# A change to a kernel

A Trainium2 kernel in raw Bass. Each change is traced through the code before it is run; then its result is given, and at the end why.

## The inputs

From the reference program:

~~~python
kernel_name = 'mk_gnn_resnorm_d2_gnn_r8_f81ab7'
~~~

The reference program's inputs, by name, type and shape:

~~~text
x: float32 [6250, 256]
src: int32 [106250]
dst: int32 [106250]
edge_weight: float32 [106250]
edge_weight_n2: float32 [106250]
L0_gnn_batch_ptr: int32 [65]
L0_gnn_W_rel: float32 [256, 256]
L0_gnn_b_rel: float32 [256]
L0_gnn_W_root: float32 [256, 256]
L0_gnn_ln1_w: float32 [256]
L0_gnn_ln1_b: float32 [256]
L0_gnn_W1: float32 [256, 256]
L0_gnn_b1: float32 [256]
L0_gnn_ln2_w: float32 [256]
L0_gnn_ln2_b: float32 [256]
L0_gnn_W2: float32 [256, 256]
L0_gnn_b2: float32 [256]
L1_gnn_gamma: float32 [256]
L1_gnn_beta: float32 [256]
L1_gnn_W_in: float32 [256, 256]
L1_gnn_b_in: float32 [256]
L1_gnn_W_out: float32 [256, 256]
L1_gnn_b_out: float32 [256]
L1_gnn_W_x2i: float32 [512, 512]
L1_gnn_b_x2i: float32 [512]
L1_gnn_W_h2h: float32 [256, 512]
~~~

## The kernel

This version passes the check below. Parts that the changes do not touch are left out, as marked.

~~~python
import concourse.bass as bass
from concourse import mybir
from contextlib import ExitStack
F32 = mybir.dt.float32
I32 = mybir.dt.int32
ALU = mybir.AluOpType
ACT = mybir.ActivationFunctionType
AX = mybir.AxisListType
ENG = mybir.EngineType
N = 6250
E = 106250
D = 256
P = 128
EPS = 1e-5
NB = -(-N // P)
NP = NB * P
LAST = N - (NB - 1) * P
UN = 8
NC = -(-E // (P * 2 * UN)) * 2 * UN
NS = -(-(NC + NB - 1) // (2 * UN)) * 2 * UN
IT = NS // (2 * UN)
TJ = -(-(NS + 12) // P)
TW = TJ * P
# ... lines 24 to 31 stand in the diff
    ctx = ExitStack()
    with ctx:
        def sb(name, shape, dt=F32):
            return ctx.enter_context(nc.sbuf_tensor(name, shape, dt))
        sems = []
        def sem(name):
            s = ctx.enter_context(nc.semaphore(name))
            sems.append(s)
            return s
        y_dram = nc.dram_tensor("y_nodes", (NP, D), F32, kind="Internal").ap()
        part_dram = nc.dram_tensor("gate_parts", (NP, 2 * D), F32, kind="Internal").ap()
        list_dram = {k: nc.dram_tensor(f"{k}_list", (P * NS, F), I32, kind="Internal").ap() for k in ("dst", "src")}
# ... lines 44 to 62 stand in the diff
        blk_i = sb("blk_i", [P, BW], I32)
        blk_f = sb("blk_f", [P, BW])
        blk_n = sb("blk_n", [P, BW])
        t_i = sb("t_i", [P, TJ], I32)
        t_f = sb("t_f", [P, TJ])
        ones = sb("ones", [P, P])
        ident = sb("ident", [P, P])
        ltri = sb("ltri", [P, P])
        cnt = sb("cnt", [P, BW])
        off = {k: sb(f"off_{k}", [P, BW]) for k in ("dst", "src")}
        tw = sb("tw", [P, 12, BW])
        twi = sb("twi", [P, BW], I32)
        ge = sb("ge", [P, TJ, NB - 1])
        bad = sb("bad", [P, 1])
        flag = sb("flag", [P, 1])
        flag_i = sb("flag_i", [P, 1], I32)
# ... lines 79 to 82 left out
        b1row = acc_a[:, 20 * D:21 * D]
        st_row = sb("st_row", [P, 2, D])
        gb = sb("gb", [P, 2, KT])
        stc = sb("stc", [P, 2, KT])
        bio = sb("bio", [P, 2, KT])
        brl = sb("brl", [P, KT])
# ... lines 89 to 95 stand in the diff
        stats = sb("stats", [P, KT, NB, 6])
        fst = sb("fst", [P, KT, 2])
        epsc = sb("epsc", [P, 1])
        mhalf = sb("mhalf", [P, 1])
        st6 = sb("st6", [P, 6, 6])
        mv = sb("mv", [P, 6, 2])
        rsd = sb("rsd", [P, 12])
        wk = acc_b[:, :]
        src_i = wk[:, 0:NC].bitcast(I32)
        dst_i = wk[:, NC:2 * NC].bitcast(I32)
        dnx_i = wk[:, 2 * NC:3 * NC].bitcast(I32)
        w_f = wk[:, 3 * NC:4 * NC]
        w2_f = wk[:, 4 * NC:5 * NC]
        src_rec = wk[:, 5 * NC:8 * NC].bitcast(I32).rearrange("p (c f) -> p c f", f=F)
        blk = {"dst": wk[:, 8 * NC:9 * NC], "src": wk[:, 9 * NC:10 * NC]}
# ... lines 111 to 116 stand in the diff
        wx = raw[:, 5 * 512:9 * 512].rearrange("p (t n) -> p t n", t=2 * KT)
# ... lines 118 to 134 stand in the diff
        s_wt = sem("weights_loaded")
        s_io = sem("iotas_made")
        s_cst = sem("constants_made")
        s_dve = sem("vector_chain")
        s_dead = sem("dead_lists_written")
        s_cnt = sem("counts_ready")
        s_tot = sem("totals_ready")
        s_tr = sem("tables_to_transpose")
        s_trd = sem("tables_transposed")
# ... lines 144 to 149 stand in the diff
        s_stg = {k: sem(f"{k}_scatter_staged") for k in ("dst", "src")}
        s_sct = {k: [sem(f"{k}_scattered{h}") for h in range(2)] for k in ("dst", "src")}
        s_rel = {k: sem(f"{k}_list_loaded") for k in ("dst", "src")}
        s_fw = sem("fused_weights_in_psum")
# ... lines 154 to 165 stand in the diff
        s_ve = sem("variance_shifted")
        d = {n: sem(n) for n in (
            "xs_loaded0", "xs_loaded1", "agg_scaled", "agg_transposed", "aggT_copied", "z1_ready", "z1_stats",
            "z1_std", "z1_norm", "r1_relu", "r1_transposed", "rT_copied", "z2_ready", "z2_stats", "z2_std",
            "o_stats", "o_std", "y_ready", "y_stored0", "y_stored1", "y_transposed", "y_statted", "rc_ready",
# ... lines 171 to 179 left out
        def wait_apart(eng, s, val):
            eng.wait_ge(s, val)
            eng.sem_inc(s_apart[eng.engine], 1)
        def tiles(eng, body):
            body(0)
# ... lines 185 to 195 stand in the diff
            sp.dma_start(xs[:, 0, :], a["x"][0:P, :]).then_inc(d["xs_loaded0"], 16)
            sp.dma_start(xT[:, 0, :].rearrange("p (t n) -> p t n", t=KT), a["xT"][:, :, 0:P]).then_inc(d["xs_loaded0"], 16)
        def tile_loads_r(sp, t, h):
            sp.wait_ge(d["o_stats"], t - 1)
            sp.dma_start(xs[:, h, :], a["x"][bass.ds(t * P, P), :]).then_inc(d[f"xs_loaded{h}"], 16)
            sp.dma_start(xT[:, h, :].rearrange("p (t n) -> p t n", t=KT),
                         a["xT"][:, :, bass.ds(t * P, P)]).then_inc(d[f"xs_loaded{h}"], 16)
        def y_store(sp, t, h):
            sp.wait_ge(d["y_ready"], t + 1)
            sp.dma_start(y_dram[bass.ds(t * P, P), :], yo[:, h, :]).then_inc(d[f"y_stored{h}"], 16)
        def p_load(sp, t):
            sp.dma_start(p_y, y_dram[bass.ds(t * P, P), :]).then_inc(d["p_y_loaded"], 16)
        def p_store(sp, t):
            sp.wait_ge(d["p_out_ready"], t + 2)
            sp.dma_start(part_dram[bass.ds(t * P, P), :], p_out).then_inc(d["p_out_stored"], 16)
            sp.wait_ge(d["p_out_stored"], 16 * t + 16)
            sp.sem_inc(d["p_out_free"], 1)
        def f_load(sp, t, q):
            sp.dma_start(yt[:, q, :], y_dram[bass.ds(t * P, P), :]).then_inc(d[f"f_loaded{q}"], 16)
            sp.dma_start(part[:, q, :], part_dram[bass.ds(t * P, P), :]).then_inc(d[f"f_loaded{q}"], 16)
        def out_store(sp, t, h):
            sp.wait_ge(d["f_out"], t + 1)
            sp.dma_start(out[bass.ds(t * P, P), :], fo[:, h, :]).then_inc(d[f"out_stored{h}"], 16)
        @block.sync
        def _(sp):
            for t, v in ((dst_i, a["dst_pc"]), (dnx_i, a["dnx_pc"]), (src_i, a["src_pc"]), (w_f, a["w_pc"]), (w2_f, a["w2_pc"])):
                sp.dma_start(t, v).then_inc(s_in, 16)
# ... lines 223 to 234 stand in the diff
                reload_list(sp, "dst")
            tile_loads(sp, 0)
            def pair(i):
                for h in (1, 0):
                    t = 2 * i + (2 - h)
                    tile_loads_r(sp, t, h)
# ... lines 241 to 250 stand in the diff
                p_load(sp, t + 1)
                p_store(sp, t)
            p_store(sp, NB - 1)
            sp.wait_ge(s_add, C_ADD + 3 * NS)
            for t in range(4):
# ... lines 256 to 263 left out
            with sp.Fori(0, (NB - 1) // 4 - 1) as i:
# ... lines 265 to 270 left out
        def scatter_pool(pool, k):
            src = lists()[k][0]
            pool.wait_ge(s_dead, 32)
            pool.wait_ge(s_pos[k], 1)
            def body(i):
                for h in range(2):
                    c = 2 * UN * i + UN * h
                    ge_(pool, s_sct[k][h], 16 * UN * i)
                    nc.gpsimd.tensor_copy(sc_s[:, h, :, :], src[:, bass.ds(c, UN), :]).then_inc(s_stg[k], 1)
                    nc.gpsimd.tensor_copy(pos_s[:, h, :], pos_i[:, bass.ds(c, UN)]).then_inc(s_stg[k], 1)
                    wait_apart(pool, s_stg[k], 4 * i + 2 * h + 2)
                    for j in range(UN):
                        nc.gpsimd.indirect_dma_start(
                            out=list_dram[k], out_offset=bass.IndirectOffsetOnAxis(ap=pos_s[:, h, j:j + 1], axis=0),
                            in_=sc_s[:, h, j, :], in_offset=None).then_inc(s_sct[k][h], 16)
            body(0)
            with pool.Fori(1, NC // (2 * UN)) as i:
                body(i)
        def gather_pool(pool, table, phase):
# ... lines 290 to 296 stand in the diff
                            in_offset=bass.IndirectOffsetOnAxis(ap=rec_s[:, h, j, 0:1], axis=0),
                        ).then_inc(s_gat[UN * h + j], 16)
        @block.gpsimd
        def _(pool):
# ... lines 301 to 312 stand in the diff
            nc.gpsimd.affine_select(out=ident[:, :], in_=ident[:, :], compare_op=ALU.not_equal, fill=1.0, base=0,
# ... lines 314 to 320 stand in the diff
            nc.gpsimd.memset(one3[0:1, :], 0.0)
            nc.gpsimd.memset(epsc[:, :], EPS)
            nc.gpsimd.memset(mhalf[:, :], -0.5).then_inc(s_cst, 1)
            pool.wait_ge(s_flag, 1)
            uns = pool.value_load(flag_i[0:1, 0:1], min_val=0, max_val=1)
            with pool.If(uns > 0):
                scatter_pool(pool, "dst")
            gather_pool(pool, a["x"], 0)
            scatter_pool(pool, "src")
# ... lines 330 to 334 left out
            def h_tile(t, q):
                pool.wait_ge(d[f"f_loaded{q}"], 8 * (t - q) + 32)
                nc.gpsimd.tensor_tensor(hh[:, q, :], yt[:, q, :], st_row[:, 0, :], ALU.mult).then_inc(s_hm, 1)
                pool.wait_ge(s_hm, t + 1)
                nc.gpsimd.tensor_tensor(hh[:, q, :], hh[:, q, :], st_row[:, 1, :], ALU.add).then_inc(d["h_ready"], 1)
            def rstd(t, h):
                pool.wait_ge(d["f_stats"], t + 3)
                nc.gpsimd.tensor_tensor(rsd[:, 4 + h:5 + h], mv[:, h, 1:2], epsc[:, :], ALU.add).then_inc(s_ve, 1)
# ... lines 343 to 353 left out
            with pool.Fori(0, (NB - 1) // 4 - 1) as i:
# ... lines 355 to 357 left out
        def scale_act(act, phase, first=0, end=IT, extra=None):
            with act.Fori(first, end) as i:
                for s in range(2 * UN):
                    t = 2 * UN * i + s
                    act.wait_ge(s_gat[s], 16 * (IT * phase) + 16 * i + 16)
                    act.wait_ge(s_mm, phase * NS + t + 1)
                    nc.scalar.activation(msg[:, s % RING, 0:D + 1], g_row[:, s, :], ACT.Copy,
                                         scale=rec_s[:, s // UN, s % UN, 2:3].bitcast(F32)).then_inc(s_msg, 1)
                    if extra is not None:
                        extra(i, s)
        @block.scalar
        def _(act):
            raw_loads = [
# ... lines 371 to 379 left out
                (gb[:, 0, :], a["gamma"]), (gb[:, 1, :], a["beta"]), (bx[0:1, :], a["b_x2i"]),
# ... lines 381 to 386 left out
            def a_tile(t, h):
                act.wait_ge(d["rc_ready"], t + 1)
                act.wait_ge(d["agg_transposed"], t + 1)
                nc.scalar.activation(aggS[:, h, :], acc_a[:, bass.ds(t * AW, D)], ACT.Copy,
                                     scale=rsd[:, h:h + 1]).then_inc(d["agg_scaled"], 1)
                act.wait_ge(d["agg_transposed"], t + 3)
# ... lines 393 to 412 left out
            b_tile(NB - 1, 0)
            act.wait_ge(d["bn_stats_ready"], 1)
            nc.scalar.activation(rsd[:, 8:8 + KT], fst[:, :, 1], ACT.Sqrt, bias=epsc[:, 0:1]).then_inc(d["bn_std"], 1)
            act.wait_ge(s_gdt, 1)
# ... lines 417 to 423 stand in the diff
                if s == 6:
                    act.wait_ge(d["p_transposed"], t + 2)
                    act.wait_ge(d["p_product"], t + 1)
                    nc.scalar.copy(p_yT, ps[4][:, 0:D])
# ... lines 428 to 433 left out
            scale_act(act, 2, NB, IT)
            def s_tile(t, h):
                ge_(act, d["f_transposed"], t - 1)
                nc.scalar.copy(s2S[:, h, :], acc_b[:, bass.ds(t * AW, D)]).then_inc(d["s2_staged"], 1)
# ... lines 438 to 446 left out
            act.wait_ge(s_add, C_ADD + 3 * NS)
# ... lines 448 to 458 left out
            with act.Fori(1, (NB - 1) // 2 - 1) as i:
                pair(i)
            pair((NB - 1) // 2 - 1)
            g_tile(NB - 1, 0)
        def steps_pe(pe, phase, first=0, end=IT, extra=None):
# ... lines 464 to 473 stand in the diff
        @block.tensor
        def _(pe):
            pe.wait_ge(s_cst, 1)
            def totals(n):
                pe.wait_ge(s_cnt, n + 1)
                nc.tensor.matmul(ps[6][:, 0:BW], ones[:, :], cnt[:, :], start=True, stop=True)
                nc.tensor.matmul(ps[6][:, 64:64 + BW], ltri[:, :], cnt[:, :], start=True, stop=True).then_inc(s_tot, 1)
                if n == 0:
                    pe.wait_ge(s_flt, 1)
# ... lines 483 to 488 stand in the diff
            for lhs, k0 in ((wrel, 0), (wroot, 1)):
                for m in range(KT):
                    for k in range(KT):
                        last = nc.tensor.matmul(ps[k0][:, m * D:(m + 1) * D], lhs[:, k, m * P:(m + 1) * P], w1T[:, k, :],
                                                start=(k == 0), stop=(k == KT - 1))
                last.then_inc(s_fw, 1)
            for k in range(KT):
                last = nc.tensor.matmul(ps[2][:, 0:D], brb[:, k, :], w1T[:, k, :], start=(k == 0), stop=(k == KT - 1))
            last.then_inc(s_fw, 1)
            n = 1
            for q, lhs in enumerate((winT, woutT)):
                for m in range(KT):
# ... lines 501 to 503 left out
                    for k in range(KT):
                        last = nc.tensor.matmul(ps[bank][:, :], lhs[:, k, m * P:(m + 1) * P], wx[:, q * KT + k, :],
                                                start=(k == 0), stop=(k == KT - 1))
                    last.then_inc(s_fw, 1)
# ... lines 508 to 510 left out
            nc.tensor.matmul(ps[5][0:3, :], one3[0:1, :], bx[0:1, :], start=False, stop=True).then_inc(s_fw, 1)
# ... lines 512 to 514 left out
            def a_tile(t, h):
                pe.wait_ge(d["agg_scaled"], t + 1)
                pe.wait_ge(d["aggT_copied"], t + 1)
                for k in range(KT):
                    last = nc.tensor.transpose(ps[0][:, k * P:(k + 1) * P], aggS[:, h, k * P:(k + 1) * P], ident[:, :])
                last.then_inc(d["agg_transposed"], 1)
# ... lines 521 to 525 left out
                for k in range(KT):
                    last = nc.tensor.matmul(ps[1][:, 0:D], aggT[:, h, k * P:(k + 1) * P], wP[:, k, :], start=False, stop=(k == KT - 1))
                last.then_inc(d["z1_ready"], 1)
            def b_tile(t, h):
                pe.wait_ge(d["r1_relu"], t + 1)
                pe.wait_ge(d["rT_copied"], t)
                for k in range(KT):
                    last = nc.tensor.transpose(ps[2][:, k * P:(k + 1) * P], u1[:, h, k * P:(k + 1) * P], ident[:, :])
                last.then_inc(d["r1_transposed"], 1)
                pe.wait_ge(d["rT_copied"], t + 1)
                pe.wait_ge(d["z2_stats"], t)
                for k in range(KT):
                    last = nc.tensor.matmul(ps[3][:, 0:D], rT[:, h, k * P:(k + 1) * P], w2T[:, k, :], start=(k == 0), stop=(k == KT - 1))
                last.then_inc(d["z2_ready"], 1)
                pe.wait_ge(d["y_ready"], t + 1)
                pe.wait_ge(d["y_statted"], t)
                for k in range(KT):
                    last = nc.tensor.transpose(ps[4][:, k * P:(k + 1) * P], yo[:, h, k * P:(k + 1) * P], ident[:, :])
                last.then_inc(d["y_transposed"], 1)
# ... lines 545 to 552 left out
            for q in range(2):
                for k in range(KT):
                    last = nc.tensor.matmul(ps[5][:, q * D + k * P:q * D + (k + 1) * P], spread[q][:, k, :], ident[:, :],
                                            start=True, stop=True)
            n = 0
            for q, wt in enumerate((b1w, b2w, wh)):
                for k in range(KT):
                    last = nc.tensor.matmul(ps[6][0:3, :], sel3[:, 2 + q, k, :], wt[:, k, :], start=(n == 0), stop=(n == 3 * KT - 1))
                    n += 1
            last.then_inc(d["bn_rows_in_psum"], 1)
            pe.wait_ge(s_gdt, 1)
            steps_pe(pe, 1)
            def p_pe(t, s):
                if s == 4:
# ... lines 567 to 569 left out
                    for q, v in enumerate((p_y, p_s1)):
                        for k in range(KT):
                            last = nc.tensor.transpose(ps[4][:, (q * KT + k) * P:(q * KT + k + 1) * P],
                                                       v[:, k * P:(k + 1) * P], ident[:, :])
                    last.then_inc(d["p_transposed"], 1)
                for n, (lhs, wt, k) in enumerate([(l, w, k) for l, w in ((p_yT, wh), (p_s1T, b1w)) for k in range(KT)]):
                    if s == 8 + n:
# ... lines 577 to 579 left out
                        last = nc.tensor.matmul(ps[5][:, :], lhs[:, k * P:(k + 1) * P], wt[:, k, :],
                                                start=(n == 0), stop=(n == 2 * KT - 1))
                        if n == 2 * KT - 1:
                            last.then_inc(d["p_product"], 1)
            steps_pe(pe, 2, 0, NB, p_pe)
            steps_pe(pe, 2, NB, IT)
            def c_tile(t, h):
# ... lines 587 to 590 left out
                for k in range(KT):
                    nc.tensor.transpose(ps[h][:, k * P:(k + 1) * P], s2S[:, h, k * P:(k + 1) * P], ident[:, :])
                nc.tensor.transpose(ps[6 + h][0:3, 0:P], rs3s[:, h, :], ident[:, :]).then_inc(d["f_transposed"], 1)
            def m_tile(t, h, q):
                pe.wait_ge(d[f"f_loaded{q}"], 8 * (t - q) + 32)
                pe.wait_ge(d["gates_ready"], t + 1)
                nc.tensor.matmul(ps[2 + h][:, :], ident[:, :], part[:, q, :], start=True, stop=False)
# ... lines 598 to 608 left out
            with pe.Fori(1, (NB - 1) // 4) as i:
# ... lines 610 to 612 left out
        def _(dve):
            v = nc.vector
            chain = [0, 0]
            def link(ins, apart=False):
                chain[0] += 1
                ins.then_inc(s_dve, 1)
                if apart:
                    wait_apart(dve, s_dve, chain[1] + chain[0])
                else:
                    dve.wait_ge(s_dve, chain[1] + chain[0])
            class looped:
                def __init__(self, n, per):
                    self.n, self.per = n, per
                def start(self, i):
                    self.at = chain[0]
                    chain[1] = i * self.per
                def end(self):
# ... lines 630 to 636 stand in the diff
                dve.sem_inc(s, c)
            dve.wait_ge(s_cst, 1)
            v.tensor_copy(node_f[:, :], node_i[:, :])
            v.tensor_copy(blk_f[:, :], blk_i[:, :])
            v.tensor_copy(t_f[:, :], t_i[:, :])
            v.memset(cnt[:, :], 0.0)
            v.memset(off["dst"][:, :], 0.0)
            v.memset(off["src"][:, :], 0.0)
            v.memset(stp[:, :], 0.0)
            v.memset(tw[:, :, :], 0.0)
            v.memset(rank_p, 0.0)
            link(v.memset(one3[0:1, 2:3], 1.0))
            link(v.tensor_scalar(blk_n[:, :], blk_f[:, :], float(P), None, ALU.mult))
            dve.wait_ge(s_in, 80)
# ... lines 651 to 657 stand in the diff
            def counts(k):
                lp = looped(NB, 1)
                with dve.Fori(0, NB) as b:
                    lp.start(b)
                    link(v.tensor_scalar(mask, blk[k], blk_f[:, bass.ds(b, 1)], None, ALU.is_equal, ALU.add,
                                         accum_out=cnt[:, bass.ds(b, 1)]))
                    lp.end()
# ... lines 665 to 668 left out
            def step_tables(k, n):
                T = lambda q: tw[:, q, :]
                tot, nsA, ns, inc, first, D_, E_, fc, lc, tmp = (T(q) for q in range(10))
                link(v.tensor_copy(tot, ps[6][:, 0:BW]))
                link(v.tensor_scalar(tmp, tot, 127.0, None, ALU.add))
                shifted(nsA, tmp)
                if k == "dst":
                    link(v.tensor_tensor_scan(E_, tot, tot, 0.0, ALU.add, ALU.max))
# ... lines 677 to 682 left out
                    link(v.scalar_tensor_tensor(ns, ns, 1.0, tmp, ALU.add, ALU.mult))
                    link(v.tensor_tensor(tmp, nsA, ns, ALU.subtract))
                    link(v.scalar_tensor_tensor(ns, tmp, flag[:, 0:1], ns, ALU.mult, ALU.add))
                else:
                    link(v.tensor_copy(ns, nsA))
                link(v.tensor_tensor_scan(inc, ns, ns, 0.0, ALU.add, ALU.max))
                link(v.tensor_tensor(first, inc, ns, ALU.subtract))
                link(v.scalar_tensor_tensor(off[k][:, 0:BW], first, float(P), ps[6][:, 64:64 + BW], ALU.mult, ALU.add))
                gt = ge[:, :, :]
                link(v.tensor_tensor(gt, t_f[:, :].unsqueeze(2).broadcast_to((P, TJ, NB - 1)),
                                     inc[:, 0:NB - 1].unsqueeze(1).broadcast_to((P, TJ, NB - 1)), ALU.is_ge))
                link(v.tensor_reduce(stp[:, TJ:2 * TJ], gt, AX.X, ALU.add))
                if k == "dst":
                    link(v.tensor_tensor(D_, fc, first, ALU.subtract))
                    link(v.scalar_tensor_tensor(tmp, D_, flag[:, 0:1], D_, ALU.mult, ALU.subtract))
                    link(v.tensor_tensor(lc[:, 0:NB - 1], tmp[:, 0:NB - 1], tmp[:, 1:NB], ALU.subtract))
                    link(v.tensor_tensor(gt, gt, lc[:, 0:NB - 1].unsqueeze(1).broadcast_to((P, TJ, NB - 1)), ALU.mult))
                    link(v.tensor_reduce(stp[:, 0:TJ], gt, AX.X, ALU.add))
                    link(v.tensor_tensor(stp[:, 0:TJ], stp[:, 0:TJ], t_f[:, :], ALU.add))
# ... lines 702 to 714 stand in the diff
                link(v.copy_predicated(rank_p, mask.bitcast(I32), scan))
            def positions(k):
                link(v.tensor_scalar(scan, rank_p, 1.0, None, ALU.subtract))
                link(v.tensor_copy(shr, scan))
                mi = mask.bitcast(I32)
                link(v.tensor_single_scalar(mi, shr, P - 1, ALU.bitwise_and))
                link(v.tensor_single_scalar(shr, shr, 7, ALU.arith_shift_right))
                link(v.scalar_tensor_tensor(pos_i, mi, float(NS), shr, ALU.mult, ALU.add))
                dve.sem_inc(s_pos[k], 1)
            records("dst", dst_i, src_i, w_f)
# ... lines 725 to 727 left out
            counts("dst")
# ... lines 729 to 732 left out
            step_tables("dst", 0)
            records("src", src_i, dst_i, w2_f)
            dve.wait_ge(s_wt, 16 * 20)
            for k in range(KT):
                v.tensor_scalar(brb[:, k, :], ones[:, :], brl[:, k:k + 1], None, ALU.mult)
# ... lines 738 to 744 left out
            v.tensor_tensor(cb[:, :], ps[2][:, 0:D], b1row, ALU.add).then_inc(s_fwc, 1)
# ... lines 746 to 750 left out
            v.memset(acc_a[:, :], 0.0).then_inc(s_az, 1)
            counts("src")
            dve.sem_inc(s_cnt, 1)
            dve.wait_ge(s_tot, 3)
            step_tables("src", 1)
# ... lines 756 to 758 left out
            with dve.If(uns > 0):
                lp = looped(NB, 3)
                with dve.Fori(0, NB) as b:
                    lp.start(b)
                    rank_block("dst", b)
                    lp.end()
                positions("dst")
                dve.wait_ge(s_rel["dst"], 16)
                used = chain[0] - keep
            with dve.If(uns < 1):
                dve.sem_inc(s_dve, used)
            dve.wait_ge(s_dve, chain[0])
            def load_table(k, at, top):
# ... lines 772 to 820 stand in the diff
                link(v.scalar_tensor_tensor(z, z, mv[:, q, 0:1], w, ALU.subtract, ALU.mult))
                return v.scalar_tensor_tensor(o, z, rsd[:, rs:rs + 1], b, ALU.mult, ALU.add)
            def count_tile(t, h):
                ge_(dve, d["agg_scaled"], t)
                link(v.tensor_scalar(rsd[:, h:h + 1], acc_a[:, bass.ds(t * AW + D + 1, 1)], 1.0, None, ALU.max))
                v.reciprocal(rsd[:, h:h + 1], rsd[:, h:h + 1]).then_inc(d["rc_ready"], 1)
            def a_tile(t, h):
                count_tile(t, h)
                dve.wait_ge(d["z1_ready"], t + 3)
                link(v.tensor_tensor(zs1, ps[1][:, 0:D], cb[:, :], ALU.add))
# ... lines 831 to 835 left out
            def b_tile(t, h):
                dve.wait_ge(d["z2_ready"], t + 3)
                link(v.tensor_tensor(zs2, ps[3][:, 0:D], rows[:, 4, :], ALU.add))
# ... lines 839 to 842 left out
                link(v.scalar_tensor_tensor(zs2, zs2, 0.0, xs[:, h, :], ALU.max, ALU.add))
# ... lines 844 to 848 left out
                v.tensor_scalar(yo[:, h, :], zs2, mv[:, 4 + h, 0:1], rsd[:, 6 + h:7 + h], ALU.subtract, ALU.mult).then_inc(d["y_ready"], 1)
            def y_stats(t, last):
                dve.wait_ge(d["y_transposed"], t + 1)
                m = LAST if last else P
                for k in range(KT):
                    ins = v.bn_stats(stats[:, k, bass.ds(t, 1), :].rearrange("p o c -> p (o c)"), ps[4][:, k * P:k * P + m])
                ins.then_inc(d["y_statted"], 1)
            PER = 2 * (1 + 2 + 2 + 2 + 3 + 1 + 1 + 1)
# ... lines 857 to 863 left out
            lp = looped((NB - 1) // 2 - 1, PER)
            with dve.Fori(1, (NB - 1) // 2) as i:
                lp.start(i - 1)
                pair(i)
                lp.end()
# ... lines 869 to 871 left out
            for k in range(KT):
                ins = v.bn_aggr(fst[:, k, :], stats[:, k, :, :].rearrange("p b c -> p (b c)"))
            ins.then_inc(d["bn_stats_ready"], 1)
            dve.wait_ge(d["bn_std"], 1)
            link(v.reciprocal(rsd[:, 8:8 + KT], rsd[:, 8:8 + KT]))
            link(v.tensor_tensor(stc[:, 0, :], rsd[:, 8:8 + KT], gb[:, 0, :], ALU.mult))
            link(v.tensor_tensor(stc[:, 1, :], fst[:, :, 0], stc[:, 0, :], ALU.mult))
# ... lines 879 to 881 left out
            for q in range(2):
                for k in range(KT):
                    ins = v.tensor_scalar(spread[q][:, k, :], ones[:, :], stc[:, q, k:k + 1], None, ALU.mult)
            ins.then_inc(d["bn_cols"], 1)
            dve.wait_ge(d["bn_rows_in_psum"], 1)
            v.tensor_copy(st_row[:, :, :].rearrange("p q n -> p (q n)"), ps[5][:, :]).then_inc(d["bn_rows_copied"], 1)
            v.tensor_tensor(r3[:, :], r3[:, :], ps[6][0:3, :], ALU.add)
            for wt in (b1w, b2w, wh):
                for k in range(KT):
                    v.tensor_scalar(wt[:, k, :], wt[:, k, :], stc[:, 0, k:k + 1], None, ALU.mult)
            v.memset(acc_a[:, :], 0.0)
            for h in range(2):
                dve.wait_ge(s_sct["src"][h], 16 * NC // 2)
            dve.wait_ge(s_stg["src"], 2 * NC // UN)
            v.memset(acc_b[:, :], 0.0)
            dve.wait_ge(d["y_stored0"], 16 * ((NB + 1) // 2))
# ... lines 898 to 906 stand in the diff
            def s_tile(t, h):
                ge_(dve, d["f_transposed"], t - 1)
                v.tensor_copy(rs3s[:, h, :], rs3[:, bass.ds(t, 1), :].rearrange("p o c -> p (o c)")).then_inc(d["rs3_staged"], 1)
            def c_tile(t, h):
# ... lines 911 to 913 left out
            def o_tile(t, h, q):
# ... lines 915 to 918 left out
                link(v.tensor_tensor(dd, dd, g_, ALU.mult))
                link(v.tensor_tensor(oo[:, h, :], n_, yt[:, q, :], ALU.add))
                link(v.tensor_tensor(oo[:, h, :], oo[:, h, :], dd, ALU.add))
                link(v.bn_stats(st6[:, h, :], oo[:, h, :]), True)
                v.bn_aggr(mv[:, h, :], st6[:, h, :]).then_inc(d["f_stats"], 1)
            def n_tile(t, h):
                dve.wait_ge(d["f_rstd"], t + 1)
                ge_(dve, d[f"out_stored{h}"], 8 * t - (8 if h else 0))
                v.tensor_scalar(fo[:, h, :], oo[:, h, :], mv[:, h, 0:1], rsd[:, 6 + h:7 + h], ALU.subtract, ALU.mult).then_inc(d["f_out"], 1)
# ... lines 928 to 942 left out
            lp = looped((NB - 1) // 4 - 2, 20)
            with dve.Fori(1, (NB - 1) // 4 - 1) as i:
                lp.start(i - 1)
                four(i)
                lp.end()
# ... lines 948 to 951 left out
def kernel(**inputs):
# ... lines 953 to 956 left out
    def edges(v, fill, shift=0):
        full = np.full(NC * P + 1, fill, v.dtype)
        full[:E] = v
        return np.ascontiguousarray(full[shift:shift + NC * P].reshape(NC, P).T)
# ... lines 961 to 966 left out
    arrays = {
        "x": x, "xT": np.ascontiguousarray(x.T.reshape(KT, P, NP).transpose(1, 0, 2)),
        "src_pc": edges(g["src"], NP - 1), "dst_pc": edges(g["dst"], NP - 1), "dnx_pc": edges(g["dst"], NP - 1, 1),
# ... lines 970 to 981 left out
    ins = {k: nc.dram_tensor(k, v.shape, mybir.dt.from_np(v.dtype), kind="ExternalInput").ap() for k, v in arrays.items()}
    out = nc.dram_tensor("out", (N, D), F32, kind="ExternalOutput").ap()
    build(nc, ins, out)
    r = run_bass_kernel_spmd(nc, [arrays], core_ids=[0])
    return r.results[0]["out"]
~~~

## The check

Each version is built for the chip and then run in the instruction-level simulator with its race detector on. The run must end, and the outputs must be finite and agree with the reference within bounds. A version can fail by a data race, a semaphore race, a deadlock, NaN or inf, wrong values, a read of memory that it has not written, or a refusal by the build. The simulator fills memory that was never written with NaN and refuses most reads of bytes that still belong to an earlier tile. The race detector takes semaphore waits and drains, with what follows from them, as order. Queue order serves between TensorE's matmuls and transposes, except in the row-tile case below; on another engine it does not order a compute instruction's write after an earlier compute instruction's read, whatever the distance. It also counts as data races, when nothing orders them, two engines on one PSUM bank and 32-partition quadrant, reads included; two matmuls from different row tiles of one tiling mode into one bank and quadrant; and two Pool instructions in which different Q7 cores both read or both write the same 16 partitions, the cores being counted from each operand's start partition. A wait on an engine's compute instruction covers its earlier compute instructions. Most reads of SBUF or PSUM bytes last written under another tensor's name are refused, padding included.

## Change 1, to the kernel above

~~~diff
--- before.py
+++ after.py
@@ -24,8 +24,12 @@
 F = 3
 AW = D + 2
 KT = D // P
+RING = 4
+HOTS = 8
+LAG = 6
 AHEAD = 12
-RING = 4
+SG = 4
+NR = NS + 16
 BW = 56
 assert BW >= IT >= NB
 def build(nc, a, out):
@@ -44,19 +48,22 @@
         steps_dram = {k: nc.dram_tensor(f"{k}_steps", (2 * TJ, P), I32, kind="Internal").ap() for k in ("dst", "src")}
         acc_a = sb("acc_a", [P, NB * AW])
         acc_b = sb("acc_b", [P, NB * AW])
-        rec = {"dst": sb("rec_dst", [P, NS, F], I32), "src": sb("rec_src", [P, NS, F], I32)}
+        rec_a = sb("rec_a", [P, NR, F], I32)
+        rec_b = sb("rec_b", [P, NR, F], I32)
         gath = sb("gath", [P, 2 * UN * (D + 1)])
         g_row = gath[:, :].rearrange("p (s d) -> p s d", d=D + 1)
         msg = sb("msg", [P, RING, AW])
-        oneh = sb("oneh", [P, RING, P])
+        oneh = sb("oneh", [P, HOTS, P])
         rec_s = sb("rec_s", [P, 2, UN, F], I32)
         ranks = sb("ranks", [P, 2 * NC])
         rank_p = ranks[:, 0:NC]
         pos_i = ranks[:, NC:2 * NC].bitcast(I32)
         pos_s = sb("pos_s", [P, 2, UN], I32)
         sc_s = sb("sc_s", [P, 2, UN, F], I32)
-        tab = {k: sb(f"tab_{k}", [1, 2 * TW], I32) for k in ("dst", "src")}
+        tab = {"dst": sb("tab_dst", [1, 2 * TW], I32),
+               "src": sb("tab_src", [1, TW], I32)}
         stp = sb("stp", [P, 16])
+        step_n = sb("step_n", [P, TW])
         stp_i = sb("stp_i", [2 * TJ, P], I32)
         node_i = sb("node_i", [P, P], I32)
         node_f = sb("node_f", [P, P])
@@ -89,7 +96,6 @@
         brb = sb("brb", [P, KT, P])
         sel3 = sb("sel3", [P, 5, KT, 3])
         one3 = sb("one3", [1, 3])
-        bx = sb("bx", [1, 2 * D])
         r3 = sb("r3", [3, 2 * D])
         rs3 = sb("rs3", [P, NB, 3])
         rs3s = sb("rs3s", [P, 2, 3])
@@ -111,6 +117,7 @@
         mask = wk[:, 10 * NC:11 * NC]
         scan = wk[:, 11 * NC:12 * NC]
         shr = wk[:, 12 * NC:13 * NC].bitcast(I32)
+        bx = wk[0:1, 13 * NC:13 * NC + 2 * D]
         raw = acc_a[:, 0:20 * D]
         wrel, wroot, w1T = (raw[:, k * 512:(k + 1) * 512].rearrange("p (t n) -> p t n", t=KT) for k in range(3))
         winT, woutT = (raw[:, (3 + k) * 512:(4 + k) * 512].rearrange("p (t n) -> p t n", t=KT) for k in range(2))
@@ -118,17 +125,18 @@
         gd = gath[:, 0:16 * D].rearrange("p (s d) -> p s d", d=D)
         xs, xT, aggS, aggT, u1, rT, yo = (gd[:, 2 * k:2 * k + 2, :] for k in range(7))
         zs1, zs2 = gd[:, 14, :], gd[:, 15, :]
-        rd = rec["dst"][:, :, :].rearrange("p c f -> p (c f)").bitcast(F32)[:, 0:10 * D].rearrange("p (s d) -> p s d", d=D)
+        rd = rec_b[:, :, :].rearrange("p c f -> p (c f)").bitcast(F32)[:, 0:10 * D].rearrange("p (s d) -> p s d", d=D)
         p_y, p_s1, p_yT, p_s1T = (rd[:, k, :] for k in range(4))
         p_out = rd[:, 4:6, :].rearrange("p s d -> p (s d)")
         yt, hh = (gd[:, 4 * k:4 * k + 4, :] for k in range(2))
         part = gd[:, 8:16, :].rearrange("p (s g) d -> p s (g d)", g=2)
         gn = ranks[:, 0:4 * D].rearrange("p (s d) -> p s d", d=D)
         s2S = ranks[:, 4 * D:6 * D].rearrange("p (s d) -> p s d", d=D)
-        rs = rec["src"][:, :, :].rearrange("p c f -> p (c f)").bitcast(F32)[:, 0:10 * D].rearrange("p (s d) -> p s d", d=D)
+        rs = rec_a[:, :, :].rearrange("p c f -> p (c f)").bitcast(F32)[:, 0:10 * D].rearrange("p (s d) -> p s d", d=D)
         s2T, oo, fo = (rs[:, 2 * k:2 * k + 2, :] for k in range(3))
         dd = rs[:, 6, :]
         r3T = oneh[0:3, 0:2, :]
+        spr = gath[:, 0:TJ * P].rearrange("p (j n) -> p j n", j=TJ)
         spread = [gd[:, q, :].rearrange("p (t n) -> p t n", t=KT) for q in range(2)]
         ps = [ctx.enter_context(nc.psum_tensor(f"ps{k}", [P, 512], F32)) for k in range(8)]
         s_in = sem("edges_loaded")
@@ -144,6 +152,8 @@
         s_tbi = sem("tables_in_rows")
         s_tbs = sem("tables_stored")
         s_tbl = sem("tables_loaded")
+        s_spr = sem("step_blocks_spread")
+        s_sprd = sem("step_blocks_in_psum")
         s_flag = sem("flag_ready")
         s_flt = sem("flag_summed")
         s_pos = {k: sem(f"{k}_positions_ready") for k in ("dst", "src")}
@@ -154,12 +164,13 @@
         s_fwc = sem("fused_weights_copied")
         s_az = sem("sums_zeroed")
         s_rec = sem("records_staged")
+        s_exp = sem("group_in_stepwise_list")
         s_gat = [sem(f"gathered{k}") for k in range(2 * UN)]
         s_msg = sem("message_scaled")
         s_oh = sem("one_hot_made")
         s_mm = sem("step_multiplied")
         s_add = sem("step_added")
-        C_MSG, C_OH, C_MM, C_ADD = 2 * UN, UN, RING, RING
+        C_MSG, C_MM, C_ADD = 2 * UN, RING, RING
         s_apart = {ENG.Pool: sem("pool_waited"), ENG.DVE: sem("vector_waited")}
         s_gdt = sem("ring_and_sums_reset")
         s_hm = sem("h_scaled")
@@ -185,11 +196,11 @@
             with eng.Fori(1, (NB - 1) // 2) as i:
                 body(i)
         def lists():
-            return {"dst": (rec["dst"], 0), "src": (src_rec, 1)}
+            return {"dst": (rec_a, 0), "src": (src_rec, 1)}
         def reload_list(sp, k):
             for h in range(2):
                 sp.wait_ge(s_sct[k][h], 16 * NC // 2)
-            sp.dma_start(rec[k][:, :, :].rearrange("p c f -> p (c f)"),
+            sp.dma_start(rec_a[:, 0:NS, :].rearrange("p c f -> p (c f)"),
                          list_dram[k].rearrange("(p c) f -> p (c f)", p=P)).then_inc(s_rel[k], 16)
         def tile_loads(sp, t):
             sp.wait_ge(s_add, C_ADD + NS)
@@ -223,12 +234,12 @@
             sp.wait_ge(s_io, 2)
             for k in ("dst", "src"):
                 sp.dma_start(list_dram[k].rearrange("(p c) f -> p (c f)", p=P),
-                             rec["src"][:, :, :].rearrange("p c f -> p (c f)")).then_inc(s_dead, 16)
+                             rec_b[:, 0:NS, :].rearrange("p c f -> p (c f)")).then_inc(s_dead, 16)
             for n, k in enumerate(("dst", "src")):
                 sp.wait_ge(s_tbi, n + 1)
                 sp.dma_start(steps_dram[k], stp_i[:, :]).then_inc(s_tbs, 16)
                 sp.wait_ge(s_tbs, 16 * n + 16)
-                sp.dma_start(tab[k][:, :], steps_dram[k].rearrange("a b -> (a b)")[None, :]).then_inc(s_tbl, 16)
+                sp.dma_start(tab[k][:, :], (steps_dram[k] if k == "dst" else steps_dram[k][TJ:2 * TJ, :]).rearrange("a b -> (a b)")[None, :]).then_inc(s_tbl, 16)
             sp.wait_ge(s_flag, 1)
             uns = sp.value_load(flag_i[0:1, 0:1], min_val=0, max_val=1)
             with sp.If(uns > 0):
@@ -241,10 +252,11 @@
                     y_store(sp, 2 * i + (1 - h), 1 - h)
             tiles(sp, pair)
             y_store(sp, NB - 1, 0)
+            sp.wait_ge(s_exp, 2 * IT)
             reload_list(sp, "src")
             sp.wait_ge(d["y_stored0"], 16 * ((NB + 1) // 2))
             sp.wait_ge(d["y_stored1"], 16 * (NB // 2))
-            sp.wait_ge(s_rec, 2 * (NS + AHEAD))
+            sp.wait_ge(s_rec, NS + AHEAD + NS // SG + 2)
             p_load(sp, 0)
             with sp.Fori(0, NB - 1) as t:
                 sp.wait_ge(d["p_transposed"], t + 2)
@@ -290,7 +302,10 @@
             with pool.Fori(0, IT) as i:
                 for h in range(2):
                     for j in range(UN):
-                        pool.wait_ge(s_rec, phase * (NS + AHEAD) + 2 * UN * i + UN * h + j + 1)
+                        if phase == 0:
+                            pool.wait_ge(s_rec, 2 * UN * i + UN * h + j + 1)
+                        elif (UN * h + j) % SG == 0:
+                            pool.wait_ge(s_rec, NS + AHEAD + (phase - 1) * (NS // SG + 2) + 4 * i + (UN * h + j) // SG + 1)
                         wait_apart(pool, s_msg, phase * NS + 2 * UN * i + UN * h + j + 1)
                         nc.gpsimd.indirect_dma_start(
                             out=g_row[:, UN * h + j, 0:D], out_offset=None, in_=table,
@@ -301,12 +316,12 @@
             nc.gpsimd.iota(node_i[:, :], pattern=[[1, P]], base=0, channel_multiplier=0).then_inc(s_io, 1)
             nc.gpsimd.iota(blk_i[:, :], pattern=[[1, BW]], base=0, channel_multiplier=0)
             nc.gpsimd.iota(t_i[:, :], pattern=[[P, TJ]], base=0, channel_multiplier=1)
-            nc.gpsimd.memset(rec["src"][:, :, 0], 0)
-            nc.gpsimd.memset(rec["src"][:, :, 1].bitcast(F32), -1.0)
-            nc.gpsimd.memset(rec["src"][:, :, 2], 0).then_inc(s_io, 1)
-            nc.gpsimd.memset(rec["dst"][:, NC:NS, 0], 0)
-            nc.gpsimd.memset(rec["dst"][:, NC:NS, 1].bitcast(F32), -1.0)
-            nc.gpsimd.memset(rec["dst"][:, NC:NS, 2], 0)
+            nc.gpsimd.memset(rec_b[:, :, 0], 0)
+            nc.gpsimd.memset(rec_b[:, :, 1].bitcast(F32), -1.0)
+            nc.gpsimd.memset(rec_b[:, :, 2], 0).then_inc(s_io, 1)
+            nc.gpsimd.memset(rec_a[:, NC:NR, 0], 0)
+            nc.gpsimd.memset(rec_a[:, NC:NR, 1].bitcast(F32), -1.0)
+            nc.gpsimd.memset(rec_a[:, NC:NR, 2], 0)
             nc.gpsimd.memset(ones[:, :], 1.0).then_inc(s_io, 1)
             nc.gpsimd.memset(ident[:, :], 0.0).then_inc(s_io, 1)
             pool.wait_ge(s_io, 4)
@@ -314,7 +329,6 @@
                                     pattern=[[-1, P]], channel_multiplier=1)
             nc.gpsimd.affine_select(out=ltri[:, :], in_=ones[:, :], compare_op=ALU.is_gt, fill=0.0, base=0,
                                     pattern=[[1, P]], channel_multiplier=-1)
-            nc.gpsimd.memset(g_row[:, :, D:D + 1], 1.0)
             nc.gpsimd.memset(msg[:, :, D + 1:D + 2], 1.0)
             nc.gpsimd.memset(rs3[:, :, 2:3], 1.0)
             nc.gpsimd.memset(sel3[:, :, :, :], 0.0)
@@ -417,7 +431,7 @@
             scale_act(act, 1)
             def p_act(t, s):
                 if s == 1:
-                    act.wait_ge(s_rec, 2 * (NS + AHEAD))
+                    act.wait_ge(s_rec, NS + AHEAD + NS // SG + 2)
                     act.wait_ge(s_add, C_ADD + 2 * NS)
                     act.wait_ge(d["p_transposed"], t + 1)
                     nc.scalar.copy(p_s1, acc_a[:, bass.ds(t * AW, D)]).then_inc(d["p_s1_staged"], 1)
@@ -464,10 +478,10 @@
             with pe.Fori(first, end) as i:
                 for s in range(2 * UN):
                     t = 2 * UN * i + s
-                    pe.wait_ge(s_oh, C_OH + phase * NS + t + 1)
+                    pe.wait_ge(s_oh, phase * (NS + LAG) + t + 1)
                     pe.wait_ge(s_msg, C_MSG + phase * NS + t + 1)
                     pe.wait_ge(s_add, phase * NS + t + 1)
-                    nc.tensor.matmul(ps[s % RING][:, 0:AW], oneh[:, s % RING, :], msg[:, s % RING, :],
+                    nc.tensor.matmul(ps[s % RING][:, 0:AW], oneh[:, s % HOTS, :], msg[:, s % RING, :],
                                      start=True, stop=True).then_inc(s_mm, 1)
                     if extra is not None:
                         extra(i, s)
@@ -483,6 +497,11 @@
                     nc.tensor.matmul(ps[6][:, 128:129], ones[:, :], bad[:, :], start=True, stop=True).then_inc(s_tot, 1)
                 pe.wait_ge(s_tr, n + 1)
                 nc.tensor.transpose(ps[7][0:2 * TJ, 0:P], stp[:, 0:2 * TJ], ident[:, :]).then_inc(s_trd, 1)
+                if n == 0:
+                    pe.wait_ge(s_spr, 1)
+                    for j in range(TJ):
+                        last = nc.tensor.matmul(ps[j // 4][:, j % 4 * P:(j % 4 + 1) * P], spr[:, j, :], ident[:, :], start=True, stop=True)
+                    last.then_inc(s_sprd, 1)
             totals(0)
             pe.wait_ge(s_wt, 16 * 20)
             pe.wait_ge(s_fwc, 1)
@@ -630,7 +649,7 @@
                     assert chain[0] - self.at == self.per, (chain[0] - self.at)
                     chain[0] = self.at + self.n * self.per
                     chain[1] = 0
-            for s, c in ((s_msg, C_MSG), (s_oh, C_OH), (s_mm, C_MM), (s_add, C_ADD), (d["agg_transposed"], 2),
+            for s, c in ((s_msg, C_MSG), (s_mm, C_MM), (s_add, C_ADD), (d["agg_transposed"], 2),
                          (d["z1_ready"], 2), (d["z2_ready"], 2), (d["aggT_copied"], 1), (d["f_stats"], 2),
                          (d["f_product"], 2), (d["gates_ready"], 2), (d["p_transposed"], 1), (d["p_product"], 1),
                          (d["p_out_free"], 1), (d["p_out_ready"], 1), (d["p_copied"], 1)):
@@ -651,7 +670,11 @@
             def records(k, key_i, row_i, wt):
                 r = lists()[k][0]
                 link(v.tensor_copy(r[:, 0:NC, 0], row_i))
-                link(v.tensor_copy(r[:, 0:NC, 1].bitcast(F32), key_i))
+                if k == "dst":
+                    link(v.tensor_copy(r[:, 0:NC, 1].bitcast(F32), key_i))
+                else:
+                    link(v.tensor_single_scalar(shr, key_i, P - 1, ALU.bitwise_and))
+                    link(v.tensor_copy(r[:, 0:NC, 1].bitcast(F32), shr))
                 link(v.tensor_copy(r[:, 0:NC, 2].bitcast(F32), wt))
                 link(v.tensor_single_scalar(shr, key_i, 7, ALU.arith_shift_right))
                 link(v.tensor_copy(blk[k], shr))
@@ -702,13 +725,18 @@
                     link(v.tensor_scalar(stp[:, 0:TJ], stp[:, 0:TJ], tmp[:, 0:1], None, ALU.subtract))
                     link(v.tensor_scalar(tmp[:, 0:1], flag[:, 0:1], float(NS - 1 - NC), float(NC), ALU.mult, ALU.add))
                     link(v.tensor_scalar(stp[:, 0:TJ], stp[:, 0:TJ], tmp[:, 0:1], None, ALU.min))
-                else:
-                    link(v.tensor_scalar(stp[:, 0:TJ], t_f[:, :], float(NS - 1), None, ALU.min))
                 dve.sem_inc(s_tr, 1)
                 dve.wait_ge(s_trd, n + 1)
                 if n:
                     dve.wait_ge(s_tbs, 16 * n)
                 v.tensor_copy(stp_i[:, :], ps[7][0:2 * TJ, 0:P]).then_inc(s_tbi, 1)
+                if n == 0:
+                    for j in range(TJ):
+                        ins = v.tensor_scalar(spr[:, j, :], ones[:, :], stp[:, TJ + j:TJ + j + 1], None, ALU.mult)
+                    ins.then_inc(s_spr, 1)
+                    dve.wait_ge(s_sprd, 1)
+                    link(v.tensor_scalar(step_n[:, 0:4 * P], ps[0][:, :], float(P), None, ALU.mult))
+                    link(v.tensor_scalar(step_n[:, 4 * P:TW], ps[1][:, 0:TW - 4 * P], float(P), None, ALU.mult))
             def rank_block(k, b):
                 link(v.tensor_scalar(mask, blk[k], blk_f[:, bass.ds(b, 1)], None, ALU.is_equal))
                 link(v.tensor_tensor_scan(scan, mask, mask, off[k][:, bass.ds(b, 1)], ALU.add, ALU.max), True)
@@ -772,49 +800,74 @@
                 return nc.values_load_multi_w_load_instructions(
                     tab[k][0:1, bass.ds(at, UN)], engines=[ENG.DVE], min_val=0, max_val=top,
                     skip_runtime_bounds_check_because="the chip clamps chunks to the list, and counts blocks up to the last")[1]
-            def stage(k, chunk, slot):
-                v.tensor_copy(rec_s[:, slot // UN, slot % UN, :],
-                              rec[k][:, bass.ds(chunk, 1), :].rearrange("p o f -> p (o f)")).then_inc(s_rec, 1)
-            def sum_steps(k, acc, phase, extra=None, per=0):
-                LAG = 3
+            def sum_steps(k, acc, phase, ranges, extra=None, per=0):
+                staged = (0, NS + AHEAD, NS + AHEAD + NS // SG + 2)[phase]
                 dve.wait_ge(s_tbl, 32)
                 if phase:
-                    dve.wait_ge(s_rec, phase * (NS + AHEAD))
+                    dve.wait_ge(s_rec, staged)
+                    dve.wait_ge(s_oh, phase * (NS + LAG))
                     dve.wait_ge(s_mm, phase * NS + RING)
-                for g in range(-(-AHEAD // UN)):
-                    chunks = load_table(k, UN * g, NS - 1)
-                    for j in range(min(UN, AHEAD - UN * g)):
-                        stage(k, chunks[j], UN * g + j)
-                lp = looped(IT, per)
-                with dve.Fori(0, IT) as i:
-                    lp.start(i)
+                def stage_one(chunk, slot):
+                    v.tensor_copy(rec_s[:, slot // UN, slot % UN, :],
+                                  rec_a[:, bass.ds(chunk, 1), :].rearrange("p o f -> p (o f)")).then_inc(s_rec, 1)
+                def stage_some(t, slot):
+                    src = rec_b if k == "dst" else rec_a
+                    v.tensor_copy(rec_s[:, slot // UN, slot % UN:slot % UN + SG, :], src[:, bass.ds(t, SG), :]).then_inc(s_rec, 1)
+                def hot(t, slot):
+                    node = rec_s[:, slot // UN, slot % UN, 1:2].bitcast(F32)
+                    o = oneh[:, slot % HOTS, :]
+                    if k == "dst":
+                        v.tensor_scalar(o, node_f[:, :], step_n[:, bass.ds(t, 1)], node, ALU.add, ALU.is_equal).then_inc(s_oh, 1)
+                    else:
+                        v.tensor_scalar(o, node_f[:, :], node, None, ALU.is_equal).then_inc(s_oh, 1)
+                if phase == 0:
+                    for g in range(-(-AHEAD // UN)):
+                        chunks = load_table(k, UN * g, NS - 1)
+                        for j in range(min(UN, AHEAD - UN * g)):
+                            stage_one(chunks[j], UN * g + j)
+                else:
+                    for g in range(2):
+                        stage_some(SG * g, SG * g)
+                for t in range(LAG):
+                    dve.wait_ge(s_rec, staged + (t + 1 if phase == 0 else t // SG + 1))
+                    hot(t, t)
+                def body(i):
                     for h in range(2):
                         g = 2 * i + h
-                        chunks = load_table(k, UN * g + AHEAD, NS - 1)
-                        blocks = load_table(k, TW + UN * g, NB - 1)
-                        def hot(j):
+                        if phase == 0:
+                            chunks = load_table(k, UN * g + AHEAD, NS - 1)
+                        blocks = load_table(k, (TW if k == "dst" else 0) + UN * g, NB - 1)
+                        for j in range(UN):
                             t = UN * g + j
-                            dve.wait_ge(s_mm, phase * NS + t + 1)
-                            v.tensor_scalar(oneh[:, (UN * h + j) % RING, :], node_f[:, :], blk_n[:, bass.ds(blocks[j], 1)],
-                                            rec_s[:, h, j, 1:2].bitcast(F32), ALU.add, ALU.is_equal).then_inc(s_oh, 1)
-                        def add(j):
-                            t = UN * g + j
+                            s = UN * h + j
+                            if phase == 0 and j == 0:
+                                dve.wait_ge(s_rec, t + UN)
+                                v.tensor_copy(rec_b[:, bass.ds(t, UN), :], rec_s[:, h, :, :]).then_inc(s_exp, 1)
+                            dve.wait_ge(s_mm, phase * NS + t + LAG - HOTS + 1 + RING)
+                            if phase == 0:
+                                dve.wait_ge(s_rec, t + LAG + 1)
+                            else:
+                                dve.wait_ge(s_rec, staged + 4 * i + (s + LAG) // SG + 1)
+                            hot(t + LAG, (s + LAG) % (2 * UN))
+                            if phase == 0:
+                                if j == UN - (AHEAD - UN):
+                                    dve.wait_ge(s_exp, g + 1)
+                                stage_one(chunks[j], (s + AHEAD) % (2 * UN))
+                            elif (s + LAG) % SG == 0:
+                                stage_some(t + LAG + SG, (s + LAG + SG) % (2 * UN))
                             dve.wait_ge(s_add, phase * NS + t + RING)
                             dve.wait_ge(s_mm, phase * NS + t + RING + 1)
                             o = acc[:, bass.ds(blocks[j] * AW, AW)]
-                            v.tensor_tensor(o, o, ps[(UN * h + j) % RING][:, 0:AW], ALU.add).then_inc(s_add, 1)
-                        for j in range(UN):
-                            dve.wait_ge(s_rec, phase * (NS + AHEAD) + UN * g + j + 1)
-                            hot(j)
-                            stage(k, chunks[j], (UN * h + j + AHEAD) % (2 * UN))
-                            if j >= LAG:
-                                add(j - LAG)
-                        for j in range(UN - LAG, UN):
-                            add(j)
-                    if extra is not None:
-                        extra(i)
-                    lp.end()
-            sum_steps("dst", acc_a, 0, extra=lambda i: rank_block("src", i), per=3)
+                            v.tensor_tensor(o, o, ps[s % RING][:, 0:AW], ALU.add).then_inc(s_add, 1)
+                for first, end, ex in ranges:
+                    lp = looped(end - first, per if ex else 0)
+                    with dve.Fori(first, end) as i:
+                        lp.start(i - first if first else i)
+                        body(i)
+                        if ex:
+                            extra(i)
+                        lp.end()
+            sum_steps("dst", acc_a, 0, ((0, IT, True),), extra=lambda i: rank_block("src", i), per=3)
             positions("src")
             def norm(o, z, q, w, b, rs):
                 link(v.reciprocal(rsd[:, rs:rs + 1], rsd[:, rs:rs + 1]))
@@ -898,9 +951,9 @@
             dve.wait_ge(d["y_stored1"], 16 * (NB // 2))
             link(v.memset(g_row[:, :, D:D + 1], 1.0))
             dve.sem_inc(s_gdt, 1)
-            sum_steps("dst", acc_a, 1)
+            sum_steps("dst", acc_a, 1, ((0, IT, False),))
             dve.wait_ge(s_rel["src"], 16)
-            sum_steps("src", acc_b, 2)
+            sum_steps("src", acc_b, 2, ((0, IT, False),))
             dve.wait_ge(s_add, C_ADD + 3 * NS)
             for q, acc in enumerate((acc_a, acc_b)):
                 link(v.tensor_copy(rs3[:, :, q:q + 1], acc[:, :].rearrange("p (b c) -> p b c", c=AW)[:, :, D:D + 1]))
~~~

### Trace

1. Hunks in order.
- Constants: HOTS=8, LAG=6, SG=4, NR=NS+16.
- Buffers: `rec_a`/`rec_b` replace `rec`; `oneh` has 8 slots; `tab_src` is halved; `step_n` is new; `bx` moves into `acc_b`.
- Views: `rd` on `rec_b`, `rs` on `rec_a`, `spr` on `gath[:, 0:TJ*P]`.
- Semaphores `s_spr`, `s_sprd` and `s_exp` are added; `C_OH` is dropped.
- SP: list reload into `rec_a`, dead lists from `rec_b`, a one-row-group "src" table, and waits on `s_exp` and the new `s_rec` total.
- Pool: new `s_rec` waits, memsets of `rec_a`/`rec_b`, and the memset of `g_row[:, :, D:D + 1]` is removed.
- ACT and PE: new counts; PE spreads steps into ps[0] and ps[1].
- DVE: src keys masked, `step_n` built, `sum_steps` rewritten.

2. Sizes. E/2048 = 51.9, so NC = 832. NB = 49, (832+48)/16 = 55, so NS = 880 and IT = 55. TJ = ceil(892/128) = 7, TW = 896, NR = 896. `bx` ends at 13*832+512 = 11328, inside 49*258 = 12642. SBUF growth per partition: rec +384, `oneh` +2048, `tab_src` -3584, `step_n` +3584, `bx` -2048, which is +384 bytes. Tensors in left-out lines keep the total from being formed.

3. Is `step_n` right? `spr[p, j, :]` holds `stp[p, TJ+j]`; the matmul with `ident` gives out[m, n] = stp[n, TJ+j], the block of step 128j+n, in every partition. Banks: j = 0..3 in ps[0], 4..6 in ps[1], and `TW - 4 * P` = 384 columns are read. `dve.wait_ge(s_sprd, 1)` orders the reads, and both copies are linked. The highest index read is t+LAG = 885 < 896. The operands are fp32 SBUF and legal. This closes.

4. Are one-hot slots overwritten early? `hot(t+6)` reuses the slot of step t-2. The wait is `t + LAG - HOTS + 1 + RING` = t-1+RING, and C_MM = RING, so t-1 products are done: steps 0..t-2. PE waits `phase * (NS + LAG) + t + 1`; phase 0 makes 6+880 increments, matching the base 886. At t=0 DVE has made hots 0..6 before add(0) waits for product 0. No cycle.

5. Staging counts. Phase 0 stages 12 + 880 = 892. At t=0, `s_rec >= 8` is met by the prologue. The stage at j=4 overwrites the first slot of the current half only after `s_exp >= g+1`. Later phases: prologue 2, then s = 2, 6, 10, 14 stage four each, 4 per trip, total 2+220. Pool asks for 892 + 4i + slot//4 + 1, which agrees. The stage at s=2 overwrites slots 12..15 of the previous trip; the `s_mm` wait shows steps through 16i done, so ACT and Pool have finished with them. The last stage starts at 16*54+14+10 = 888 and ends at 891 < 896. SP and ACT wait for 1114 = 892+222, the end of phase 1. This closes.

6. Masked src keys: `shr` is written by the AND under a link, then copied to fp32. The aligned src list gives each chunk one block, and `node_f` is 0..127, so equality is right; dead entries are -1 and match nothing. `tab_src` reads reach 872+8 = 880 < 896. Closed.

7. Who orders the dead-list DMA out of `rec_b` before DVE's first `v.tensor_copy(rec_b[...])`? With `uns > 0`, Pool waits `s_dead >= 32`, then scatters, SP waits `s_sct`, and DVE waits `s_rel`: ordered. With `uns < 1` that chain is skipped; `s_tbl >= 32` counts later DMAs of the same queue, and the Trainium skill's page on DMA bandwidth and descriptors says a shared queue does not order DMA completions. In the printed lines that path is a possible race, but whether the drawn edges take it is not shown, and a wait might stand in left-out lines.

8. Who writes `g_row[:, :, D]` before phase 0? The gather writes `g_row[:, UN * h + j, 0:D]`, columns 0..255 of each 257-wide slot. `scale_act` reads `g_row[:, s, :]`, all 257, into `msg[..., 0:D + 1]`. The removed `nc.gpsimd.memset(g_row[:, :, D:D + 1], 1.0)` was the printed first writer.

9. Could something else fill it? `spr` covers `gath` columns 0..895. Column D of slot s is 257s+256: 256, 513, 770, 1027, ... Slots 0, 1 and 2 receive block numbers from `spr`, not 1.0; slots 3..15 at 1027..4111 receive nothing. The remaining `link(v.memset(g_row[:, :, D:D + 1], 1.0))` stands after the residual stage and before `sum_steps("dst", acc_a, 1, ...)`, too late for phase 0. The views `gd` (xs, xT, ...) are loaded after `s_add >= C_ADD + NS`, also after phase 0. No hunk adds a memset before phase 0.

10. Follow it. In phase 0, ACT step 3 reads column 1027, never written, so the simulator's NaN fill. The NaN would enter `msg[:, 3, 256]`, then the matmul's column 256 and `acc_a`. The count is column D+1, so the phase 0 mean might avoid column D, but the read itself happens on every schedule. That column would be wrong even for slots 0..2. Phase 1 is covered by the late memset.

11. Weighing. The read of the unwritten column D in slots 3..15 of `gath` by ACT in the first phase is certain on both `uns` paths. The `rec_b` race of step 7 depends on the flag and could be met slightly earlier when the edges are sorted. The counts of the new pipeline agree. The forecast is that the run stops on a read of memory never written, in the first pass over the edges.

Verdict before the run: it reads memory that it has not written, or goes out of bounds (chance of passing: 6 in 100).

### Result

The version read memory that it had not written, or went out of bounds.

~~~text
RuntimeError: Attempt to read data for sbuf tensor gath (id: 10) accessed memory that's partially uninitialized
~~~

## Trying a fix

Steps 8 to 10 found it: `gath (id: 10)` is partially uninitialized at column D of slots 3 to 15. A Vector memset after `s_sprd` supplies 1.0 and clears what `spr` left in slots 0 to 2. Step 7's possible `rec_b` race gets a wait on `s_dead`.

~~~diff
--- before.py
+++ after.py
@@ -738,4 +738,6 @@
                     link(v.tensor_scalar(step_n[:, 0:4 * P], ps[0][:, :], float(P), None, ALU.mult))
                     link(v.tensor_scalar(step_n[:, 4 * P:TW], ps[1][:, 0:TW - 4 * P], float(P), None, ALU.mult))
+                    link(v.memset(g_row[:, :, D:D + 1], 1.0))
+                    dve.wait_ge(s_dead, 32)
             def rank_block(k, b):
                 link(v.tensor_scalar(mask, blk[k], blk_f[:, bass.ds(b, 1)], None, ALU.is_equal))
~~~

`s_sprd` puts the memset after PE has read `spr`, and the later `s_rec` and `s_gat` waits carry it to ACT's first read. The link adds one static count outside any loop. SP issues both dead-list DMAs before any table wait, so `s_dead` reaches 32 without a cycle. The remaining risk is a fault in the new staging or one-hot pipeline that this read hid, though its counts agree on recount. Chance of passing: 84 in 100.

The patched version deadlocked.

~~~text
DeadlockException: Deadlock detected!
simulate(): machine quiescent with 9 timeline(s) still parked — deadlock:
  Core 0: DVE waits for an instruction of its own.
  The program has branches, so an instruction said to be still to come may never run.
  Core 0: DVE is stuck at I-5464 (FusedRegOps, just before kernel.py:822): records_staged (Sem130) is 894 and must be >= 895. DVE I-4210 (TensorCopy, kernel.py:817) would add 1, but comes 3 instructions after this wait, on the same engine; 9 more instructions would add to it.
  Core 0: ACT is stuck at I-1474 (RegisterAlu, just before kernel.py:378): gathered8 (Sem140) is 880 and must be >= 896. PL I-901 (DMACopy, kernel.py:310) would add 16, but comes 3 instructions after I-896, where PL is stuck; 1 more instruction would add to it.
[cut]
~~~

### A second try, on top of the first

The uninitialized read is gone; another fault that it hid now shows. At the start of phase 1 `staged` is 892 and the prologue stages steps 0 to 7 in two groups, so `s_rec` is 894. At i = 0, s = 2, step 8 needs 892 + 8 // 4 + 1 = 895, but its own `stage_some` comes after that wait, on the same engine: the message's 3 instructions. That call also starts at t + LAG + SG = 12, so steps 8 to 11 would never be staged. ACT at `gathered8`, 880 against 896, starves behind Pool; the message is cut after it. The repair stages step t + LAG into its own slot before the hot waits. A third prologue group would also do, but moves the total 222 at every printed wait.

~~~diff
--- before.py
+++ after.py
@@ -850,4 +850,6 @@
                                 dve.wait_ge(s_rec, t + LAG + 1)
                             else:
+                                if (s + LAG) % SG == 0:
+                                    stage_some(t + LAG, (s + LAG) % (2 * UN))
                                 dve.wait_ge(s_rec, staged + 4 * i + (s + LAG) // SG + 1)
                             hot(t + LAG, (s + LAG) % (2 * UN))
@@ -856,6 +858,4 @@
                                     dve.wait_ge(s_exp, g + 1)
                                 stage_one(chunks[j], (s + AHEAD) % (2 * UN))
-                            elif (s + LAG) % SG == 0:
-                                stage_some(t + LAG + SG, (s + LAG + SG) % (2 * UN))
                             dve.wait_ge(s_add, phase * NS + t + RING)
                             dve.wait_ge(s_mm, phase * NS + t + RING + 1)
~~~

The third group now brings `s_rec` to 895 before the wait, and four groups a trip keep the total 222 that SP, ACT and Pool expect. Groups run 0 to 887 without a gap. The overwritten slots held steps t-8 to t-5, whose products the preceding `s_mm` wait covers. No wait cycle appears on recount. What remains is a later fault in phases 1 and 2 or the residual stages that neither run reached. Chance of passing: 83 in 100.

The patched version passed the check.

The pass confirms the column D memset and the reordered staging together; the patched version was not run on a chip. Both are cures and keep the change. The wait on `s_dead` was not tested alone, so its need is unproven. Staging in phases 1 and 2 now starts four steps closer to use. The second forecast's "the residual stages that neither run reached" is false: DVE stood in phase 1, past them. Its "steps t-8 to t-5" is false too: the staging at `t` starts with step t+6 and reuses the slots of steps t-10 to t-7, which the preceding `s_mm` wait, covering steps through t-2, still protects. The first forecast's "its counts agree on recount" is also false: the wait for step 8 in phase 1 needs 895 where only 894 had been made.

## Why change 1 failed

Two rules decide. The check refuses most reads of unwritten bytes, ACT's read here among them, even in a column whose value is not used later. Before the change, `nc.gpsimd.memset(g_row[:, :, D:D + 1], 1.0)` protected ACT's read, because the gather fills columns 0 to D-1 only.

The second fault was hidden behind the first: a wait cannot be met by an increment that the same engine makes only after it. The change's grouped staging skipped the third group, which the hot of step 8 in phase 1 needs. Before the change, DVE staged each step singly, twelve ahead (`AHEAD`), and each wait counted an increment already issued.

On a chip the unwritten read alone looks harmless: matmul columns are separate, the printed phase 0 users take columns 0 to D-1 and D+1, and `v.memset(acc_a[:, :], 0.0)` clears the sum before phase 1. Left-out users are unseen. The wait would hang there too, as the Trainium skill's page on debugging hangs lists unsatisfiable waits among the causes.

The trace in hindsight. Steps 8 to 10 decided the first result, with the right cause.

Step 5 is false where it says that Pool's count "agrees" and in "This closes". It added up the increments, but did not list which steps they staged or whether each came before the wait that needs it. The run after the first try showed the deadlock. Step 11's "The counts of the new pipeline agree" falls too.

Step 7's doubt about `rec_b` is not settled by any run: the patched version adds `dve.wait_ge(s_dead, 32)`, but no run tested it alone. The doubt leaned partly on unseen lines.

To carry over. When a change deletes an initialising memset, compare the columns each writer fills with the columns each reader takes before the next memset. When it groups staging, list the step numbers staged by the prologue and first loop trip against the wait just before each.
